# A change to a kernel

A Trainium2 kernel in Tile for eight cores. Each change is traced through the code before it is run; then its result is given, and at the end why.

## The inputs

From the reference program:

~~~python
kernel_name = 'mk_cond_resid_d2_seqx_r4_eee6aa'
~~~

The reference program's inputs, by name, type and shape, before any split over the cores:

~~~text
x: bfloat16 [8, 512, 256]
cond_8: bfloat16 [8, 8]
L0_cond_skill_gate: bfloat16 [8, 256, 1024]
L0_cond_skill_up: bfloat16 [8, 256, 1024]
L0_cond_skill_down: bfloat16 [8, 1024, 256]
L0_cond_shared_gate: bfloat16 [256, 1024]
L0_cond_shared_up: bfloat16 [256, 1024]
L0_cond_shared_down: bfloat16 [1024, 256]
L1_cond_W_base: bfloat16 [256, 256]
L1_cond_b_base: bfloat16 [256]
L1_cond_As: bfloat16 [8, 16, 256]
L1_cond_Bs: bfloat16 [8, 256, 16]
~~~

## The kernel

This version passes the check below.

~~~python
import concourse.bass as bass
import concourse.tile as tile
from concourse import mybir
from concourse.libnrt import (
    PhysicalAddress,
    get_dma_mask_from_physical,
    logical_to_physical_core_id,
)
BF16 = mybir.dt.bfloat16
F32 = mybir.dt.float32
U32 = mybir.dt.uint32
ACT = mybir.ActivationFunctionType
ALU = mybir.AluOpType
ENG = mybir.EngineType
P = 128
T = 512
H = 256
I = 1024
NI = I // P
CHUNKS = [(0, 128, 4), (128, 128, 4), (256, 112, 4), (368, 96, 4), (464, 48, 8)]
def input_shard_spec():
    mesh = ("core_a", "core_b", "hbm")
    return {"x": (mesh, None, None), "cond_8": (mesh, None)}
def body(nc, tc, cp, wp, pp, osb, ins):
    x, cond = ins["x"], ins["cond_8"]
    sk = [ins["L0_cond_skill_gate"], ins["L0_cond_skill_up"], ins["L0_cond_skill_down"]]
    sh = [ins["L0_cond_shared_gate"], ins["L0_cond_shared_up"], ins["L0_cond_shared_down"]]
    w_base, b_base = ins["L1_cond_W_base"], ins["L1_cond_b_base"]
    As, Bs = ins["L1_cond_As"], ins["L1_cond_Bs"]
    xn = [cp.tile([P, 2, H], BF16, name=f"xn{h}") for h in range(2)]
    xv = x[0].rearrange("(h q p) c -> h p q c", p=P, q=2)
    sw = [
        cp.tile([P, 2, I], BF16, name="swg"),
        cp.tile([P, 2, I], BF16, name="swu"),
        cp.tile([P, NI, H], BF16, name="swd"),
    ]
    condb = cp.tile([P, 8], BF16, name="condb")
    sv = [sh[j].rearrange("(k p) i -> p k i", p=P) for j in range(2)]
    sv.append(sh[2].rearrange("(k p) h -> p k h", p=P))
    def load_s(j, a, b):
        if j < 2:
            nc.sync.dma_start(out=sw[j][:, :, a * P : b * P], in_=sv[j][:, :, a * P : b * P])
        else:
            nc.sync.dma_start(out=sw[j][:, a:b, :], in_=sv[j][:, a:b, :])
    nc.sync.dma_start(out=xn[0][:], in_=xv[0])
    load_s(0, 0, 2)
    load_s(1, 0, 2)
    nc.sync.dma_start(out=xn[1][:], in_=xv[1])
    load_s(0, 2, 8)
    load_s(1, 2, 8)
    load_s(2, 0, 2)
    nc.sync.dma_start(out=condb[:], in_=cond[0:1, :].to_broadcast([P, 8]))
    load_s(2, 2, 4)
    load_s(2, 4, 8)
    warm = cp.tile([P, T], BF16, name="warm")
    nc.vector.memset(warm[:], 0.0)
    tiny = cp.tile([P, 1], BF16, name="tiny")
    nc.scalar.activation(out=tiny[:], in_=warm[:, 0:1], func=ACT.Gelu_apprx_tanh)
    ident = cp.tile([P, P], BF16, name="ident")
    nc.gpsimd.memset(ident[:], 0.0)
    nc.gpsimd.affine_select(
        out=ident[:], in_=ident[:], compare_op=ALU.not_equal, fill=1.0,
        base=0, pattern=[[-1, P]], channel_multiplier=1,
    )
    ones = cp.tile([1, P], BF16, name="ones")
    nc.gpsimd.memset(ones[:], 1.0)
    wb = cp.tile([P, 2, H], BF16, name="wb")
    asb = cp.tile([P, H], BF16, name="asb")
    bsb = cp.tile([P, 2, 8, 16], BF16, name="bsb")
    bb = cp.tile([P, H], BF16, name="bb")
    wer = cp.tile([P, 1], BF16, name="wer")
    wps = pp.tile([P, T], F32, name="wps", tag="g")
    def warm_up(n):
        nc.tensor.matmul(wps[:, 0:n], warm[:, 0:P], warm[:, 0:n], start=True, stop=True)
    for n in (512, 512, 512, 512):
        warm_up(n)
    xT = cp.tile([P, 2, T], BF16, name="xT")
    def transpose_x(q):
        src = xn[q // 2][:, q % 2, :]
        tp = [pp.tile([P, P], BF16, name="tp", tag="misc" if ct else "y") for ct in range(2)]
        for ct in range(2):
            nc.tensor.transpose(tp[ct][:], src[:, ct * P : ct * P + P], ident[:])
        nc.vector.tensor_copy(xT[:, 0, q * P : q * P + P], tp[0][:])
        nc.scalar.activation(out=xT[:, 1, q * P : q * P + P], in_=tp[1][:], func=ACT.Copy)
    cf = cp.tile([P, 8], F32, name="cf")
    mx = cp.tile([P, 8], F32, name="mx")
    mi = cp.tile([P, 8], U32, name="mi")
    dif = cp.tile([P, 2], F32, name="dif")
    we = cp.tile([P, 2], F32, name="we")
    def router():
        nc.vector.tensor_copy(cf[:], condb[:])
        nc.vector.max(out=mx[:], in_=cf[:])
        nc.vector.max_index(out=mi[:], in_max=mx[:], in_values=cf[:])
        nc.vector.tensor_tensor(out=dif[:, 0:1], in0=mx[:, 0:1], in1=mx[:, 1:2], op=ALU.subtract)
        nc.vector.tensor_tensor(out=dif[:, 1:2], in0=mx[:, 1:2], in1=mx[:, 0:1], op=ALU.subtract)
    def weights_of_experts():
        nc.scalar.activation(out=we[:], in_=dif[:], func=ACT.Tanh, scale=0.5)
        nc.vector.tensor_scalar(out=we[:], in0=we[:], scalar1=0.5, scalar2=0.5, op0=ALU.mult, op1=ALU.add)
    def misc_loads():
        nc.sync.dma_start(out=wb[:], in_=w_base.rearrange("(k p) c -> p k c", p=P))
        nc.sync.dma_start(out=asb[:], in_=As.rearrange("e r c -> (e r) c"))
        nc.sync.dma_start(out=bb[:], in_=b_base.rearrange("(a o) -> a o", a=1).to_broadcast([P, H]))
        nc.sync.dma_start(
            out=wer[:], in_=cond.rearrange("a (e o) -> (a e) o", o=1).to_broadcast([8, 16])
        )
        for ot in range(2):
            nc.sync.dma_start(
                out=bsb[:, ot, :, :], in_=Bs[:, ot * P : ot * P + P, :].rearrange("e o r -> o e r")
            )
    ew = []
    def load_experts():
        for e in range(2):
            ev = nc.sync.value_load(mi[0:1, e : e + 1], min_val=0, max_val=7)
            tiles = [
                cp.tile([P, 2, I], BF16, name=f"ewg{e}"),
                cp.tile([P, 2, I], BF16, name=f"ewu{e}"),
                cp.tile([P, NI, H], BF16, name=f"ewd{e}"),
            ]
            for j in range(3):
                nc.sync.dma_start(
                    out=tiles[j][:],
                    in_=sk[j][bass.ds(ev, 1), :, :].rearrange("o (k p) i -> p (o k) i", p=P),
                )
            ew.append(tiles)
            if e == 0:
                misc_loads()
    TS = CHUNKS[-1][0]
    x1a = cp.tile([P, 2, TS], F32, name="x1a")
    hs = cp.tile([P, NI, T], BF16, name="hs")
    def mm2(dst, w, it, a, b):
        for k in range(2):
            nc.tensor.matmul(
                dst, w[:, k, it * P : it * P + P], xT[:, k, a:b],
                start=(k == 0), stop=(k == 1), skip_group_check=True,
            )
    def act_mul(g, u, hh):
        ga = wp.tile(list(g.shape), BF16, name="ga", tag="ga")
        nc.scalar.activation(out=ga[:], in_=g[:], func=ACT.Gelu_apprx_tanh)
        nc.vector.tensor_tensor(out=hh, in0=u[:], in1=ga[:], op=ALU.mult)
    def gu(wg, wu, its, t0, tn, scal, split=1):
        g = pp.tile([P, len(its), tn], F32, name="g", tag="g")
        u = pp.tile([P, len(its), tn], F32, name="u", tag="u")
        for n, it in enumerate(its):
            mm2(g[:, n, :], wg, it, t0, t0 + tn)
        for n, it in enumerate(its):
            mm2(u[:, n, :], wu, it, t0, t0 + tn)
        ga = wp.tile(list(g.shape), BF16, name="ga", tag="ga")
        nc.scalar.activation(out=ga[:], in_=g[:], func=ACT.Gelu_apprx_tanh)
        m = len(its) // split
        hh = [wp.tile([P, m, tn], BF16, name="hh", tag=f"hh{s}") for s in range(split)]
        for s in range(split):
            nc.vector.scalar_tensor_tensor(
                out=hh[s][:], in0=u[:, s * m : s * m + m, :], scalar=scal,
                in1=ga[:, s * m : s * m + m, :], op0=ALU.mult, op1=ALU.mult,
            )
        return lambda n: hh[n // m][:, n % m, :]
    def down(wd, its, rhs, dst, first, last, ht_major=False, own_bank=False, start_at=None):
        order = [(n, ht) for n in range(len(its)) for ht in range(2)]
        if ht_major:
            order.sort(key=lambda a: a[1])
        for n, ht in order:
            it = its[n]
            nc.tensor.matmul(
                dst(ht), wd[:, it, ht * P : ht * P + P], rhs(n),
                start=(first and n == 0 and (own_bank or ht == 0)) or (n, ht) == start_at,
                stop=(last and n == len(its) - 1),
                skip_group_check=True,
            )
    msb = cp.tile([P, 2, H], BF16, name="msb")
    bsT = cp.tile([P, H], BF16, name="bsT")
    def prep_a():
        wsc = cp.tile([P, 1], F32, name="wsc")
        nc.vector.tensor_scalar(out=wsc[:], in0=wer[:], scalar1=2.0, scalar2=None, op0=ALU.mult)
        tp = pp.tile([P, H], BF16, name="tpb", tag="y")
        for ot in range(2):
            nc.tensor.transpose(
                tp[:, ot * P : ot * P + P], bsb[:, ot, :, :].rearrange("p e r -> p (e r)"), ident[:]
            )
        nc.vector.tensor_scalar(out=bsT[:], in0=tp[:], scalar1=wsc[:, 0:1], scalar2=None, op0=ALU.mult)
    def prep_b():
        for ct in range(2):
            mp = pp.tile([P, H], F32, name="mp", tag="y")
            nc.tensor.matmul(mp[:], asb[:, ct * P : ct * P + P], bsT[:], start=True, stop=False,
                             skip_group_check=True)
            for ot in range(2):
                nc.tensor.matmul(
                    mp[:, ot * P : ot * P + P], wb[:, ot, ct * P : ct * P + P], ident[:],
                    start=False, stop=(ot == 1), skip_group_check=True,
                )
            o = (1 - ct) * P
            d = ct * P
            nc.vector.tensor_copy(msb[:, ct, o : o + P], mp[:, o : o + P])
            nc.vector.tensor_tensor(
                out=msb[:, ct, d : d + P], in0=mp[:, d : d + P], in1=ident[:], op=ALU.add
            )
    fins = []
    def final(k, t0, tn, y):
        x1 = wp.tile([P, 2, tn], BF16, name="x1", tag="x1")
        nc.vector.tensor_tensor(out=x1[:], in0=y[:], in1=x1a[:, :, t0 : t0 + tn], op=ALU.add)
        def pe():
            fo = pp.tile([P, H], F32, name="fo", tag="misc")
            for ct in range(2):
                nc.tensor.matmul(
                    fo[:tn, :], x1[:, ct, :], msb[:, ct, :], start=(ct == 0), stop=(ct == 1)
                )
            nc.vector.tensor_tensor(out=osb[k][:tn, :], in0=fo[:tn, :], in1=bb[:tn, :], op=ALU.add)
        fins.append(pe)
    pend = []
    def push(fn, depth=1):
        pend.append(fn)
        while len(pend) > depth:
            pend.pop(0)()
    transpose_x(0)
    transpose_x(1)
    g01 = [pp.tile([P, T], F32, name="g", tag="g") for _ in range(2)]
    u01 = [pp.tile([P, T], F32, name="u", tag="u") for _ in range(2)]
    for q in range(2):
        for it in range(2):
            mm2(g01[it][:, q * P : q * P + P], sw[0], it, q * P, q * P + P)
    mm2(u01[0][:, 0:256], sw[1], 0, 0, 256)
    transpose_x(2)
    transpose_x(3)
    mm2(u01[1][:, 0:256], sw[1], 1, 0, 256)
    for it in range(2):
        mm2(g01[it][:, 256:512], sw[0], it, 256, 512)
        mm2(u01[it][:, 256:512], sw[1], it, 256, 512)
        act_mul(g01[it], u01[it], hs[:, it, :])
    router()
    load_experts()
    yacc = [pp.tile([P, TS], F32, name=f"yacc{ht}", tag="y") for ht in range(2)]
    for it in range(NI):
        if it > 1:
            g = pp.tile([P, T], F32, name="g", tag="misc" if it == 2 else "g")
            u = pp.tile([P, T], F32, name="u", tag="misc" if it == 2 else "u")
            mm2(g[:], sw[0], it, 0, T)
            mm2(u[:], sw[1], it, 0, T)
            act_mul(g, u, hs[:, it, :])
        if it == 2:
            weights_of_experts()
        def dn(it=it):
            down(sw[2], [it], lambda n: hs[:, it, 0:TS], lambda ht: yacc[ht][:], it == 0, it == NI - 1,
                 own_bank=True)
            if it == NI - 1:
                for ht in range(2):
                    nc.vector.tensor_tensor(
                        out=x1a[:, ht, :], in0=yacc[ht][:], in1=xT[:, ht, 0:TS], op=ALU.add
                    )
        push(dn, 2 if it < 6 else 1)
    def filler(a, b):
        down(sw[2], list(range(a, b)), lambda n: hs[:, a + n, TS:T], lambda ht: yl[ht][:], False, False)
    n = 0
    nk = len(CHUNKS)
    for k, (t0, tn, per) in enumerate(CHUNKS):
        lastc = k == nk - 1
        if lastc:
            yl = [pp.tile([P, tn], F32, name=f"yl{ht}", tag="y") for ht in range(2)]
            y = None
        else:
            y = pp.tile([P, 2, tn], F32, name="y", tag="misc" if k in (0, 3) else "y")
        for e in range(2):
            for i0 in range(0, NI, per):
                its = list(range(i0, i0 + per))
                first, end = e == 0 and i0 == 0, e == 1 and i0 + per == NI
                hh = gu(ew[e][0], ew[e][1], its, t0, tn, we[:, e : e + 1],
                        split=1)
                n += 1
                if lastc and end:
                    fins.pop(0)()
                def dn(e=e, its=its, hh=hh, y=y, k=k, t0=t0, tn=tn, end=end, first=first, lastc=lastc):
                    if lastc and first:
                        nc.tensor.matmul(yl[1][:], ident[:], xT[:, 1, t0 : t0 + tn],
                                         start=True, stop=False, skip_group_check=True)
                    down(ew[e][2], its, hh,
                         (lambda ht: yl[ht][:]) if lastc else (lambda ht: y[:, ht, :]),
                         first and not lastc, end, ht_major=lastc and end,
                         start_at=(0, 0) if lastc and first else None)
                    if end and not lastc:
                        final(k, t0, tn, y)
                push(dn)
                if n == 2:
                    prep_a()
                if n == 3:
                    prep_b()
                if fins and not lastc and i0 > 0:
                    fins.pop(0)()
    t0, tn, _ = CHUNKS[-1]
    filler(0, NI)
    pend.pop(0)()
    x1 = [wp.tile([P, tn], BF16, name=f"x1l{ht}", tag=f"x1l{ht}") for ht in range(2)]
    nc.vector.tensor_tensor(out=x1[0][:], in0=yl[0][:], in1=xT[:, 0, t0 : t0 + tn], op=ALU.add)
    nc.scalar.activation(out=x1[1][:], in_=yl[1][:], func=ACT.Copy)
    fo = [pp.tile([P, P], F32, name=f"fol{o}", tag="misc") for o in range(2)]
    for o in range(2):
        nc.tensor.matmul(fo[o][:tn, :], ones[:, 0:tn], bb[0:1, o * P : o * P + P], start=True, stop=False,
                         skip_group_check=True)
    for ct in range(2):
        for o in range(2):
            nc.tensor.matmul(
                fo[o][:tn, :], x1[ct][:], msb[:, ct, o * P : o * P + P],
                start=False, stop=(ct == 1), skip_group_check=True,
            )
    nc.vector.tensor_copy(osb[nk - 1][:tn, 0:P], fo[0][:tn, :])
    nc.scalar.activation(out=osb[nk - 1][:tn, P:H], in_=fo[1][:tn, :], func=ACT.Copy)
def kernel(tc, ins, outs):
    nc = tc.nc
    out = outs[0]
    with (
        tc.tile_pool(name="const", bufs=1) as cp,
        tc.tile_pool(name="work", bufs=3) as wp,
        tc.tile_pool(name="ps", bufs=2, space=bass.MemoryType.PSUM) as pp,
    ):
        recv = cp.tile([P, 8, len(CHUNKS), H], BF16, name="recv")
        osb = [cp.tile([P, H], BF16, name=f"osb{k}") for k in range(len(CHUNKS))]
        with tc.collective(
            replica_groups=[list(range(8))], shared_outs=[recv[:]], sems=len(CHUNKS)
        ) as cc:
            with tc.manual_schedule(engines={ENG.PE, ENG.DVE, ENG.Activation}):
                body(nc, tc, cp, wp, pp, osb, ins)
            for arm in tc.SwitchCoreId([ENG.Pool, ENG.SP], n=512):
                node = arm.node_id_4
                rank = arm.logical % 8
                base = arm.logical - rank
                if rank != 0:
                    dst = PhysicalAddress.from_phys(logical_to_physical_core_id(base, node & 1), node_id=node)
                    mask = get_dma_mask_from_physical(arm.pa.phys, dst.phys)
                    for k, (t0, tn, _) in enumerate(CHUNKS):
                        cc.remote_dma(
                            recv[:tn, rank, k, :], osb[k][:tn, :], remote_sem=cc.sems[k],
                            pid=dst.pnc, routing_id=dst.rid, dma_engine_mask=mask,
                        )
                else:
                    tot = 0
                    cc.wait_entry_barrier(synchronizes=[recv[:]])
                    dst = logical_to_physical_core_id(base, node & 1)
                    for r in range(1, 8):
                        src = logical_to_physical_core_id(base + r, node & 1)
                        tot += bin(get_dma_mask_from_physical(src, dst)).count("1")
                    for k, (t0, tn, _) in enumerate(CHUNKS):
                        nc.sync.dma_start(out=out[0, t0 : t0 + tn, :], in_=osb[k][:tn, :])
                        cc.wait_inc(cc.sems[k], tot, acquire=[recv[:, :, k, :]])
                        nc.sync.dma_start(
                            out=out[1:8, t0 : t0 + tn, :].rearrange("b t c -> t b c"),
                            in_=recv[:tn, 1:8, k, :],
                        )
~~~

## The check

Each version is built for the chip and then run in the instruction-level simulator with its race detector on. The run must end, and the outputs must be finite and agree with the reference within bounds. A version can fail by a data race, a semaphore race, a deadlock, NaN or inf, wrong values, a read of memory that it has not written, or a refusal by the build. The simulator fills memory that was never written with NaN and refuses most reads of bytes that still belong to an earlier tile. Tile gives a tile its slot at its first write; tiles of one tag take their slots in the order in which the code first writes them, while other ready work may be reordered; a deadlock over slots is found when the kernel is built.

## Change 1, to the kernel above

~~~diff
--- before.py
+++ after.py
@@ -17,7 +17,7 @@
 H = 256
 I = 1024
 NI = I // P
-CHUNKS = [(0, 128, 4), (128, 128, 4), (256, 112, 4), (368, 96, 4), (464, 48, 8)]
+CHUNKS = [(0, 128, 4), (128, 128, 4), (256, 128, 4), (384, 80, 4), (464, 48, 8)]
 def input_shard_spec():
     mesh = ("core_a", "core_b", "hbm")
     return {"x": (mesh, None, None), "cond_8": (mesh, None)}
@@ -246,8 +246,9 @@
                         out=x1a[:, ht, :], in0=yacc[ht][:], in1=xT[:, ht, 0:TS], op=ALU.add
                     )
         push(dn, 2 if it < 6 else 1)
-    def filler(a, b):
-        down(sw[2], list(range(a, b)), lambda n: hs[:, a + n, TS:T], lambda ht: yl[ht][:], False, False)
+    def filler(a, b, start_at=None):
+        down(sw[2], list(range(a, b)), lambda n: hs[:, a + n, TS:T], lambda ht: yl[ht][:], False, False,
+             start_at=start_at)
     n = 0
     nk = len(CHUNKS)
     for k, (t0, tn, per) in enumerate(CHUNKS):
@@ -265,15 +266,14 @@
                         split=1)
                 n += 1
                 if lastc and end:
+                    nc.tensor.matmul(yl[1][:], ident[:], xT[:, 1, t0 : t0 + tn],
+                                     start=True, stop=False, skip_group_check=True)
+                    filler(0, 2, start_at=(0, 0))
                     fins.pop(0)()
                 def dn(e=e, its=its, hh=hh, y=y, k=k, t0=t0, tn=tn, end=end, first=first, lastc=lastc):
-                    if lastc and first:
-                        nc.tensor.matmul(yl[1][:], ident[:], xT[:, 1, t0 : t0 + tn],
-                                         start=True, stop=False, skip_group_check=True)
                     down(ew[e][2], its, hh,
                          (lambda ht: yl[ht][:]) if lastc else (lambda ht: y[:, ht, :]),
-                         first and not lastc, end, ht_major=lastc and end,
-                         start_at=(0, 0) if lastc and first else None)
+                         first and not lastc, end, ht_major=lastc and end)
                     if end and not lastc:
                         final(k, t0, tn, y)
                 push(dn)
@@ -284,7 +284,7 @@
                 if fins and not lastc and i0 > 0:
                     fins.pop(0)()
     t0, tn, _ = CHUNKS[-1]
-    filler(0, NI)
+    filler(2, NI)
     pend.pop(0)()
     x1 = [wp.tile([P, tn], BF16, name=f"x1l{ht}", tag=f"x1l{ht}") for ht in range(2)]
     nc.vector.tensor_tensor(out=x1[0][:], in0=yl[0][:], in1=xT[:, 0, t0 : t0 + tn], op=ALU.add)
~~~

### Trace

1. Hunks in diff order.
   - Hunk 1 alters `CHUNKS`: chunk 2 becomes (256, 128, 4) and chunk 3 becomes (384, 80, 4). This touches tags `g`, `u`, `y`, `misc`, `ga`, `hh0` and `x1`, plus `osb`, `recv`, `out` and five collective semaphores.
   - Hunk 2 gives `filler` a `start_at` argument that it passes to `down`.
   - Hunk 3 moves the identity matmul into `yl[1]` ahead of `fins.pop(0)()`, adds `filler(0, 2, start_at=(0, 0))` there, and removes the starts into `yl` from `dn`.
   - Hunk 4 shortens the tail filler to `filler(2, NI)`.

2. Do the chunks still tile 0..512? 0+128 = 128, 128+128 = 256, 256+128 = 384, 384+80 = 464, 464+48 = 512. `TS = CHUNKS[-1][0]` stays 464, so `x1a`, `yacc` and the `hs[:, it, 0:TS]` slices keep their shapes. Chunk 3 reads `x1a[:, :, 384:464]`, which ends exactly at TS. There is no gap or overlap.

3. Do the PSUM tiles still fit a bank? `g` and `u` in chunk 2 are [128, 4, 128] fp32, 512 values and 2048 bytes. The Trainium skill, on the PSUM page, gives 2 KiB per bank and one matmul output within one bank, so this is exactly full, the same size as chunk 0. Chunk 3 has 4·80 = 320 values and the last has 8·48 = 384. `y` is 2·128·4 = 1024 bytes at most. Four tags with two slots each make 8 banks, unchanged. In SBUF, `ga`, `hh0` and `x1` already had maxima set by 128-wide chunks, so nothing grows.

4. Is chunk 3 legal at 80 rows? `x1[:, ct, :]` is an 80-column stationary operand, and `fo[:80, :]` starts at partition 0. `osb[3][:80, :]` is written by DVE from `fo[:80, :]` and `bb[:80, :]`, all starting at partition 0. The 80 rows touch quadrants 0 to 2. The `start` at ct 0 clears those and ct 1 adds to the same rows, so quadrant rounding reaches only rows nobody reads.

5. Do semaphore counts on the receiving core still agree? `tot` sums mask bits over ranks 1..7 and contains no chunk width. The sender uses `osb[k][:tn, :]` with `dma_engine_mask=mask`. The concern is whether a width uses fewer engines than the mask names. 80 = 16·5, so it divides by 16, 8, 4 and 2, as do 128 and 48, which stay in the list. How `remote_dma` spreads work is not printed, but 80 adds no divisor problem for power-of-two mask sizes. Each chunk keeps its own `cc.sems[k]`, and the receiver reads `recv[:tn, 1:8, k, :]` with the same `tn` that the senders wrote, so no unwritten partition is read.

6. Now the order at the last chunk, run by hand. On entering k=4, `pend` holds the dn of (k=3, e=1, i0=4).
   - k=4, e=0: `gu` with its = 0..7, then `push(dn)` pops the chunk 3 dn, which calls `final(3, 384, 80, y)` and leaves `fins = [pe3]`. `pend` holds dn_e0.
   - k=4, e=1: `gu`; end is True. Next come the identity matmul into `yl[1]`, `filler(0, 2, ...)`, and pe3. `push(dn)` then runs dn_e0.
   - Tail: `filler(2, NI)`, then `pend.pop(0)()` runs dn_e1.
   `pe3` is the only closure left: pe0, pe1 and pe2 are popped at i0=4 of e=0 in chunks 1, 2 and 3. The pop does not meet an empty list.

7. Does every accumulation begin with a start? In `filler(0, 2, start_at=(0, 0))`, `order` is (0,0), (0,1), (1,0), (1,1). At (0,0), `(n, ht) == start_at` gives start=True on `yl[0]`. At (0,1), start is False, onto `yl[1]`, already begun by the identity matmul with `start=True`. After that all are False: `filler` passes first False, dn_e0 evaluates `first and not lastc` as False, and `start_at` defaults to None, which never equals a tuple. So each bank gets one start, on its first matmul.

8. Can one start erase the other? The PSUM page says a first matmul clears bits over a whole bank on the quadrants written. `yl[0]` and `yl[1]` are separate tiles of tag `y`, and PSUM tiles are padded to one bank, so their banks differ. `pe3` writes `fo` under tag `misc`, a third bank, with its own start and stop inside one closure. An earlier `fo` also ran beside an open group: fo2 comes after y3's first matmul. The group check on `fo` therefore concerns another bank only.

9. Are all terms summed once? Filler rows 0,1 and then 2..7 cover NI = 8. With a=2, `its[n]` = 2+n and `hs[:, a + n, TS:T]` uses the same index. Expert 0 and expert 1 are each added once. The residual enters `yl[1]` through `ident` and `xT[:, 1, 464:512]`, and enters `yl[0]` by the DVE add. The final stop lies in dn_e1 with `end` True, where ht_major has n == 7 for both halves. The sum is the earlier one in a different order.

10. Could the earlier first write of `yl` block on a slot? First writes in tag `y` run: mp tiles, y of k=1, y of k=2, yl[1], yl[0]. `yl[1]` is still first written before `yl[0]`, as in the old dn. The slot of y1 is freed by the DVE add in `final(1)`, traced at the first push of k=2. That of y2 is freed by `final(2)`, at the first push of k=3. Both DVE adds precede everything at k=4, and they depend on PE matmuls issued earlier. No wait points forward. Tag `misc` keeps its order: y3, fo2, fo3, fol0, fol1.

11. PE order also has to be free of cycles. The new matmuls need `xT`, `ident`, `sw[2]` and `hs`, all written before chunk 0 ends. None depends on `ga` or `hh` of k=4. pe3 then waits for the DVE `x1` add of `final(3)`. In DVE order that add comes after the e=0 `hh` multiply and before the e=1 one. The e=0 multiply needs g and u of e=0, already issued on PE. This closes.

12. Names: `yl` is bound at k=4 before `filler` is called. `t0` and `tn` at the moved matmul are 464 and 48, matching `yl`'s shape [128, 48]. The unused `first` default of dn is harmless.

13. Weighing: no fault was followed to a failure. The riskiest new access is the early filler accumulating into `yl[1]` and `yl[0]`; it is closed by the identity matmul with `start=True` and by `start_at=(0, 0)` in separate banks. The residual doubt is the unprinted `remote_dma` at 80 rows. The forecast is that the version passes.

Verdict before the run: it passes the check (chance of passing: 92 in 100).

### Result

The version passed the check.

## Why change 1 passed

A near version read memory that it had not written, or went out of bounds:

~~~text
concourse.bass_interp.WorkerFailure: Worker process crashed during simulation: 1 (exit code 1), 2 (exit code 1), 3 (exit code 1), 4 (exit code 1), 5 (exit code 1), 6 (exit code 1), 7 (exit code 1), 8 (exit code 1)
Worker 1 raised RuntimeError: Attempt to read data for psum tensor yl0_844 (id: 70) accessed memory that's potentially conflicting with
- y_463 (line 259, id: 40)
(The other workers' errors are in this exception's `raised`, and on stderr.)
~~~

From that version to this one:

~~~diff
--- before.py
+++ after.py
@@ -247,6 +247,7 @@
                     )
         push(dn, 2 if it < 6 else 1)
-    def filler(a, b):
-        down(sw[2], list(range(a, b)), lambda n: hs[:, a + n, TS:T], lambda ht: yl[ht][:], False, False)
+    def filler(a, b, start_at=None):
+        down(sw[2], list(range(a, b)), lambda n: hs[:, a + n, TS:T], lambda ht: yl[ht][:], False, False,
+             start_at=start_at)
     n = 0
     nk = len(CHUNKS)
@@ -266,14 +267,12 @@
                 n += 1
                 if lastc and end:
-                    filler(0, 2)
+                    nc.tensor.matmul(yl[1][:], ident[:], xT[:, 1, t0 : t0 + tn],
+                                     start=True, stop=False, skip_group_check=True)
+                    filler(0, 2, start_at=(0, 0))
                     fins.pop(0)()
                 def dn(e=e, its=its, hh=hh, y=y, k=k, t0=t0, tn=tn, end=end, first=first, lastc=lastc):
-                    if lastc and first:
-                        nc.tensor.matmul(yl[1][:], ident[:], xT[:, 1, t0 : t0 + tn],
-                                         start=True, stop=False, skip_group_check=True)
                     down(ew[e][2], its, hh,
                          (lambda ht: yl[ht][:]) if lastc else (lambda ht: y[:, ht, :]),
-                         first and not lastc, end, ht_major=lastc and end,
-                         start_at=(0, 0) if lastc and first else None)
+                         first and not lastc, end, ht_major=lastc and end)
                     if end and not lastc:
                         final(k, t0, tn, y)
~~~

The easiest place to break was the first matmul into each `yl` bank. `filler(0, 2, ...)` is traced before `push(dn)` runs expert 0's dn, so the matmuls placed there, not that dn, now open both banks. The identity matmul with `start=True` opens `yl[1]`. `start_at=(0, 0)` makes the filler's matmul at n 0, ht 0 open `yl[0]`. Every later matmul there has start False, including dn's: `first and not lastc` is False.

The near version called `filler(0, 2)` bare, with the starts still inside dn. Its first matmul into `yl[0]` had start False, so it would add to what the slot held. The message says a read for `yl0_844` met bytes of `y_463`. `y` for chunks 1 and 2 shares tag `y` with `yl`; with two slots and `yl[0]` first written, `y_463` is likely chunk 1's tile. The passing kernel was protected by dn running before its tail `filler(0, NI)`.

The deciding rule comes from the PSUM page (a group lacking `first_mm` adds to earlier contents where the bit is set) and from the message. By that page, the near version's later starts in dn would also have cleared the bits, so the filler's first terms would be overwritten; not run. The new chunks still end at 464 and 512, and no PSUM tile exceeds 2048 bytes.

On a chip. No chip run of this version is shown, and a pass in the simulator leaves that open.

The trace in hindsight. The forecast was right. Step 7 decided it: one start per `yl` bank, on its first matmul, with dn's starts into `yl` gone. Step 6 supplies the order it needs, filler before expert 0's dn, and step 10 the slot reuse.

One false step, 12: "The unused `first` default of dn is harmless." It is used: dn still passes `first and not lastc`, which is True for the first dn of chunks 0 to 3 and starts `y`; step 7 itself evaluates that expression.

Step 5 rested on the unprinted `remote_dma`. The pass settles its 80-row doubt for the simulator only. The other counts hold on recounting: 320 and 384 values, eight banks, `fo2` after chunk 3's first `y` matmul.

To carry over. When accumulating matmuls are moved ahead of the closure that opened their PSUM bank, list the matmuls per bank in the order in which deferred closures really run, and check that the first into each bank carries the start and no later one does while a group in that bank is still open.
